# A change to a kernel

A Trainium2 kernel in raw Bass. Each change is traced through the code before it is run; then its result is given, and at the end why.

## The inputs

The reference program's inputs, by name, type and shape:

~~~text
x: float32 [32, 64, 1024]
itok_B_0_15: int32 [32]
L0_cond_weights: float32 [16, 64, 64]
L0_ffn_w_gate: float32 [8, 341, 128]
L0_ffn_w_up: float32 [8, 341, 128]
L0_ffn_w_down: float32 [8, 128, 341]
~~~

## The kernel

This version passes the check below. Parts that the changes do not touch are left out, as marked.

~~~python
from contextlib import ExitStack
import concourse.bass as bass
from concourse import mybir
ALU = mybir.AluOpType
ACT = mybir.ActivationFunctionType
F32 = mybir.dt.float32
F16 = mybir.dt.float16
I32 = mybir.dt.int32
AX = mybir.AxisListType
P = 128
TOK = 256
SUB = TOK // P
TRIPLES = [(1, 2, 3), (1, 4, 5), (1, 7, 6), (2, 4, 6), (2, 5, 7), (3, 4, 7), (3, 6, 5)]
GAM = (1, -1, 1, 1)
TAU = (-1, 1, -1, -1)
G2 = (-1, 1)
T2 = (-1, 1)
def octonion_signs():
    s = {(0, 0): 1}
    for i in range(1, 8):
        s[0, i] = 1
        s[i, 0] = 1
        s[i, i] = -1
    for a, b, c in TRIPLES:
        for x, y in ((a, b), (b, c), (c, a)):
            s[x, y] = 1
            s[y, x] = -1
    return [[s[i ^ k, i] for i in range(8)] for k in range(8)]
RHO = (1, 1, 1, 1, 1, 1, 1, -1)
KAPPA = (1, 1, 1, -1, 1, 1, 1, 1)
F_SIGN = {(0, 0): (1, 1, -1, 1), (0, 1): (1, -1, -1, -1), (1, 0): (-1, 1, 1, -1), (1, 1): (1, 1, -1, -1)}
def parity(n):
    return -1 if bin(n).count("1") % 2 else 1
def weight(*terms):
    return tuple(sorted(terms))
def plan():
    e = octonion_signs()
    part, q, pr, r = {}, {}, {}, {}
    for K in range(4):
        for p in range(4):
            a, b, c, d = e[K][p], e[K][p + 4], e[K + 4][p], e[K + 4][p + 4]
            A = K ^ p
            B = A + 4
# ... lines 44 to 51 left out
    for a in range(2):
        for b in range(2):
            X, Y = part[2 * a, 2 * b], part[2 * a, 2 * b + 1]
            Z, W = part[2 * a + 1, 2 * b], part[2 * a + 1, 2 * b + 1]
# ... lines 56 to 63 left out
    for K in range(4):
        for h in range(2):
            total = {}
            def add(w, f, i):
                for j, s in w:
                    total[j, i] = total.get((j, i), 0) + s * f
            def add_s(w, f, p):
                add(w, f, p)
                add(w, f * TAU[p], p + 4)
# ... lines 73 to 98 left out
def build(nc, x, cond, cond_w, w_gate, w_up, w_down, out):
    NB, C, D = x.shape
    H8, D8 = w_gate.shape[1], w_gate.shape[2]
    NT = NB * C // TOK
    BPT = TOK // C
    assert D8 == P and D == 8 * P and 2 * C == P and w_down.shape == (8, P, H8)
    WIN = [0, P, H8 - P]
    DUP = 2 * P - WIN[2]
    NQ = len(WIN)
    CHUNKS = [(K, w) for w in range(NQ) for K in range(4)]
    NC = len(CHUNKS)
    NU = NC // 2
    NR = 2 * NQ
    NOP = 14
    HALF = D // 2
    TOP = float(2 ** 12)
    Y_AFTER = {2: 0, 4: 1, 6: 2, 8: 3}
    Y_AFTER_FIRST = {6: 0, 7: 1, 8: 2, 9: 3}
    TURN_AFTER = {1: 0, 3: 1, 5: 2}
    Y_MAX_AFTER, Y_CHAIN_AFTER = 9, 10
    BACK_AFTER = (5, 7)
    LAST_OF_DVE = (1, 3)
    LAST_OF_POOL = tuple(k for k in range(NR) if k not in LAST_OF_DVE)
    G_AFTER = 9
    POOL_SLOTS = (6, 8)
    Y_PIECES = [slice(8, 14), slice(0, 4), slice(4, 8)]
# ... lines 125 to 129 left out
    NSLOT = len(slots)
    xr = x.rearrange("b c t -> (b c) t")
    outr = out.rearrange("b c t -> (b c) t")
    with ExitStack() as ctx:
        def sb(name, shape, dt):
            return ctx.enter_context(nc.sbuf_tensor(name, shape, dt))
        def sem(name):
            return ctx.enter_context(nc.semaphore(name))
# ... lines 138 to 154 left out
        ud_sb = sb("ud_sb", [P, 2, 2, P], F32)
        wd_sb = sb("wd_sb", [P, 2, 2, 2, P], F32)
# ... lines 157 to 161 left out
        ps = ctx.enter_context(nc.psum_tensor("ps", [P, 8, 512], F32))
# ... lines 163 to 176 left out
        def col(n, w=1):
            return small[:, n:n + w]
# ... lines 179 to 184 left out
        h_max1, h_all, h_pow, h_down, h_up, down_scale = col(23), col(24), col(25), col(26), col(27), col(28)
        warm = col(29)
        h_max = col(32, NC)
        Q_BANK, Y_BANK = 6, 7
        def bank_r(s, m):
            return ps[:, 3 * s + m, :].rearrange("p (h t) -> p h t", h=2)
        def bank_pr(s):
            return ps[:, 3 * s + 2, :].rearrange("p (m t) -> p m t", m=2)
        bank_q = ps[:, Q_BANK, :].rearrange("p (m t) -> p m t", m=2)
        def bank_y(T, r):
            n = [Y_BANK, 0, 1, 2][r] if isinstance(T, int) and T == 0 else Y_BANK
            return ps[:, n, :].rearrange("p (i t) -> p i t", i=2)
        total = ps[:, Q_BANK, 0:1]
        def bank_t(n):
            return ps[:, n, :].bitcast(F16).rearrange("p (j d) -> p j d", j=8)
        def down_banks(s):
            return {"c0": ps[:, 3 * s, :].rearrange("p (k o) -> p k o", k=4),
                    "c1": ps[:, 3 * s + 1, :].rearrange("p (k o) -> p k o", k=4),
                    "u0": ps[:, 3 * s + 2, :].rearrange("p (r h o) -> p r h o", r=2, h=2),
                    "u1": ps[:, Q_BANK + s, :].rearrange("p (r h o) -> p r h o", r=2, h=2)}
# ... lines 205 to 251 left out
        down_scale_ready = sem("down_scale_ready")
        h_hi_ready = sem("h_hi_ready")
        h_lo_ready = sem("h_lo_ready")
        pairs_ready = sem("pairs_ready")
        z_ready = sem("z_ready")
        z_ready_last = sem("z_ready_last")
        pairs_ready_last = sem("pairs_ready_last")
        z_hi_ready = sem("z_hi_ready")
        z_lo_ready = sem("z_lo_ready")
        parts_read = sem("parts_read")
        last_c_done = sem("last_c_done")
        last_u1_done = sem("last_u1_done")
        down_done = sem("down_done")
        ud_ready = sem("ud_ready")
        wd_ready = sem("wd_ready")
        c_added = sem("c_added")
        w_added = sem("w_added")
        o_ready = sem("o_ready")
        def rows_of(T):
            if isinstance(T, int) and T == NT - 1:
                return h_f_flat[:, 0:SUB * D].rearrange("p (s t) -> p s t", s=SUB)
            return o_sb[:]
        def wd_of(T, s):
            if isinstance(T, int) and (T, s) == (NT - 2, SUB - 1):
                return g_sb[:].rearrange("p a r (h o) -> p a r h o", h=2)
            return wd_sb[:]
        def round_buffer(T, k):
            if isinstance(T, int) and T == NT - 1 and k > 0:
                return x_in[:, k - 1].rearrange("p (r t) -> p r t", r=4) if k < 3 else y_f[:, 4 * k - 12:4 * k - 8]
            return z_f[:]
        def pair_up(eng, add, pairs, k):
            w, v = divmod(k, 2)
            for r0 in range(2):
                signs = [KAPPA[2 * a + 1 + 4 * v] * parity(r0) for a in range(2)]
                a_runs = [(slice(0, 2), signs[0])] if signs[0] == signs[1] else [
                    (slice(a, a + 1), signs[a]) for a in range(2)]
                for a, sign in a_runs:
                    c = 4 * w + 2 * a.start
                    n = a.stop - a.start
                    op = add(pairs[:, a, r0, :], h_f[:, c:c + 2 * n - 1:2, v, :],
                             h_f[:, c + 1:c + 2 * n:2, v, :], sign)
            return op
        def finish_round(add, dst, pairs):
            add(dst[:, 0:2], pairs[:, 0], pairs[:, 1], 1)
            return add(dst[:, 2:4], pairs[:, 0], pairs[:, 1], -1)
        def later(T):
            return not isinstance(T, int) or T > 0
        easy = [w for w, n in slots.items() if n >= 8 and len(w) == 2 and w[0][1] > 0]
        by_pool = [easy[-n:] for n in POOL_SLOTS]
        DVE_SLOTS = [NSLOT - 8 - n for n in POOL_SLOTS]
        g_blocks = []
        for (h, v), f in F_SIGN.items():
            for r in range(4):
                r1, r0 = divmod(r, 2)
                terms = [(4 * (h ^ v) + 2 * a + (r0 ^ (f[2 * a] != f[2 * a + 1])), f[2 * a] * (1, parity(r1))[a])
                         for a in range(2)]
                g_blocks.append((down_u[:, :, v, r, h, :], tuple(terms)))
        g_of_dve = [b for b in g_blocks if b[1][0][1] < 0 and b[1][1][1] < 0]
        g_of_pool = [b for b in g_blocks if b not in g_of_dve]
        def back_to_outputs(eng, T, s, r0, halves=range(2)):
            n = SUB * T + s
            if r0 == 0:
                eng.wait_ge(c_added, n + SUB + 1)
                eng.wait_ge(wd_ready, n + SUB + 1)
            o = rows_of(T)[:, s, :].rearrange("p (h a b o) -> p h a b o", h=2, a=2, b=2)
            for h in halves:
                for k0 in range(2):
                    signs = [RHO[4 * h + 2 * k1 + k0] * parity(k0 & r0) for k1 in range(2)]
                    k1_runs = [(slice(0, 2), signs[0])] if signs[0] == signs[1] else [
                        (slice(k1, k1 + 1), signs[k1]) for k1 in range(2)]
                    for k1, sign in k1_runs:
                        dst = o[:, h, k1, k0, :]
                        last = eng.tensor_tensor(dst, dst, wd_of(T, s)[:, k1, r0, h, :],
                                                 ALU.add if sign > 0 else ALU.subtract)
            return last
        block = ctx.enter_context(nc.Block())
        @block.sync
        def _(sp):
            def load_x(T):
                if later(T):
                    sp.wait_ge(y_done, 4 * T)
                sp.dma_start(x_in[:], xr[bass.ds(T * TOK, TOK), :].rearrange("(s p) t -> p s t", p=P)
                             ).then_inc(x_loaded, 16)
            def load_cond(T):
                for b in range(BPT):
                    h = b % 2
                    which = sp.value_load(idx_sb[0:1, bass.ds(T * BPT + b, 1)], min_val=0,
                                          max_val=cond_w.shape[0] - 1)
                    sp.dma_start(cond_bd[C * h:C * h + C, b // 2, C * h:C * h + C],
                                 cond_w[bass.ds(which, 1), :, :].rearrange("a c d -> (a c) d")
                                 ).then_inc(cond_loaded, 16)
            def load_residual(T):
                if isinstance(T, int) and T == NT - 1:
                    sp.wait_ge(h_lo_ready, NC * T + 4)
                    sp.wait_ge(z_lo_ready, NR * T + 3)
                elif later(T):
                    sp.wait_ge(out_stored, 16 * SUB * T)
                sp.dma_start(rows_of(T), xr[bass.ds(T * TOK, TOK), :].rearrange("(s p) t -> p s t", p=P)
                             ).then_inc(residual_loaded, 16)
            def store(T, s):
                sp.wait_ge(o_ready, SUB * T + s + 2)
                sp.dma_start(outr[bass.ds(T * TOK + s * P, P), :], rows_of(T)[:, s, :]).then_inc(out_stored, 16)
            sp.dma_start(idx_sb[:], cond.rearrange("(a b) -> a b", a=1)).then_inc(idx_loaded, 16)
            for w in range(NQ):
                sp.dma_start(raw[0][:, w], w_gate[:, WIN[w]:WIN[w] + P, :].rearrange("j o d -> o j d")
                             ).then_inc(gate_loaded[w], 16)
            load_x(0)
            sp.wait_ge(idx_loaded, 16)
            sp.wait_ge(cond_zeroed, 1)
            load_cond(0)
            for w in range(NQ):
                sp.dma_start(raw[1][:, w], w_up[:, WIN[w]:WIN[w] + P, :].rearrange("j o d -> o j d")
                             ).then_inc(up_loaded[w], 16)
            sp.dma_start(raw_down, w_down.rearrange("j o d -> o j d")).then_inc(down_loaded, 16)
            load_x(1)
            load_cond(1)
            sp.wait_ge(transposed, 3 * NQ)
            load_residual(0)
            load_x(2)
            load_cond(2)
            store(0, 0)
            with sp.Fori(2, NT - 1) as T:
                load_x(T + 1)
                load_cond(T + 1)
                store(T - 2, 1)
                load_residual(T - 1)
                store(T - 1, 0)
            store(NT - 3, 1)
            load_residual(NT - 2)
            load_residual(NT - 1)
            store(NT - 2, 0)
            store(NT - 2, 1)
            store(NT - 1, 0)
            for h in range(2):
                sp.wait_ge(o_ready, SUB * NT + h + 1)
                sp.dma_start(outr[bass.ds((NT - 1) * TOK + P, P), h * HALF:(h + 1) * HALF],
                             rows_of(NT - 1)[:, 1, h * HALF:(h + 1) * HALF]).then_inc(out_stored, 16)
            sp.wait_ge(out_stored, 16 * (SUB * NT + 1))
        @block.gpsimd
        def _(pool):
            pool.memset(ones[:], 1.0).then_inc(ones_set, 1)
            pool.memset(ones_w2[:], 1.0).then_inc(ones_set, 1)
            pool.memset(ident[:], 0.0).then_inc(ones_set, 1)
            pool.memset(cond_bd[:], 0.0).then_inc(cond_zeroed, 1)
            pool.wait_ge(ones_set, 3)
            pool.memset(ones_w2[0:DUP, :], 0.0).then_inc(ones_set, 1)
            pool.affine_select(out=ident[:], in_=ident[:], compare_op=ALU.not_equal, fill=1.0, base=0,
                               pattern=[[-1, P]], channel_multiplier=1).then_inc(ident_set, 1)
            def signed_add(dst, a, b, sign):
                return pool.tensor_tensor(dst, a, b, ALU.add if sign > 0 else ALU.subtract)
            def all_max(T, own_ready, own, everyone, done):
                pool.wait_ge(own_ready, T + 1)
                pool.sem_inc(reduce_due, 1)
                pool.partition_all_reduce(everyone, own, P, bass.bass_isa.ReduceOp.max).then_inc(done, 1)
            def all_max_h(T):
                all_max(T, h_max1_ready, h_max1, h_all, h_all_ready)
            def all_max_y(T):
                all_max(T, y_max_ready, y_max, y_all, y_all_ready)
            def sum_y(T):
                pool.wait_ge(y_copied, 4 * T + 4)
                if later(T):
                    pool.wait_ge(y_ready, 3 * T)
                for lo, hi in ((0, 1), (1, 2), (2, 4)):
                    signed_add(y_f[:, 8 + lo:8 + hi], y_f[:, lo:hi], y_f[:, 4 + lo:4 + hi], TAU[lo]
                               ).then_inc(y_summed, 1)
                pool.wait_ge(y_summed, 5 * T + 3)
                for b in range(2):
                    signed_add(y_f[:, 12 + b], y_f[:, 8 + 2 * b], y_f[:, 9 + 2 * b], T2[b]
                               ).then_inc(y_summed, 1)
            assert TAU[2] == TAU[3]
            def pairs(T, k):
                pool.wait_ge(h_ready, NC * T + 4 * (k // 2) + 4)
                pool.wait_ge(z_ready, NR * T + k + 1)
                pair_up(pool, signed_add, h_pairs, k).then_inc(pairs_ready, 1)
            def finish(T, k):
                pool.wait_ge(pairs_ready, NR * T + k + 1)
                pool.wait_ge(z_lo_ready, NR * T + k + 1)
                finish_round(signed_add, round_buffer(T, k), h_pairs).then_inc(z_ready, 1)
            def round_of_last_tile(k):
                T, i = NT - 1, LAST_OF_POOL.index(k)
                if k == 0:
                    pool.wait_ge(y_done, 4 * NT)
                    pool.wait_ge(y_ready, 3 * NT)
                    pool.wait_ge(z_lo_ready, NR * T + 1)
                pool.wait_ge(z_ready, NR * T + i + 1)
                pair_up(pool, signed_add, h_pairs, k).then_inc(pairs_ready, 1)
                pool.wait_ge(pairs_ready, NR * T + i + 1)
                finish_round(signed_add, round_buffer(T, k), h_pairs).then_inc(z_ready, 1)
            def back(T, s):
                back_to_outputs(pool, T, s, 0).then_inc(w_added, 1)
                pool.wait_ge(w_added, SUB * T + s + 1)
                back_to_outputs(pool, T, s, 1).then_inc(o_ready, 1)
            def first_rounds(T):
                pairs(T, 0)
                finish(T, 0)
                pairs(T, 1)
            def other_rounds(T):
                for k in range(1, NR):
                    finish(T, k)
                    if k + 1 < NR:
                        pairs(T, k + 1)
            def add_terms(dst, get, w):
                (ja, sa), (jb, sb_) = w
                return signed_add(dst, get(ja), get(jb), sb_) if sa > 0 else signed_add(dst, get(jb), get(ja), -1)
            def build_slots(m):
                t = table[m]
                pool.wait_ge(turned, NQ * (m + 1))
                for w in by_pool[m]:
                    add_terms(t[:, slots[w]], lambda j: t[:, j], w).then_inc(slots_by_pool, 1)
            def down_weights():
                pool.wait_ge(turned, 3 * NQ)
                pool.memset(down_t[0:DUP, NQ - 1], 0.0).then_inc(dup_zeroed, 1)
                pool.wait_ge(dup_zeroed, 1)
                for r0 in range(2):
                    signed_add(down_pairs[:, :, r0::2, :], down_t[:, :, 0::2, :], down_t[:, :, 1::2, :],
                               parity(r0)).then_inc(down_paired, 1)
                pool.wait_ge(down_paired, 2)
                for dst, w in g_of_pool:
                    add_terms(dst, lambda j: down_pairs[:, :, j, :], w).then_inc(down_g_ready, 1)
            pool.sem_inc(z_ready, 1)
            all_max_y(0)
# ... lines 473 to 478 left out
            all_max_h(0)
            first_rounds(0)
            with pool.Fori(1, NT - 1) as T:
                other_rounds(T - 1)
                sum_y(T + 1)
                all_max_y(T + 1)
                all_max_h(T)
                first_rounds(T)
            other_rounds(NT - 2)
            all_max_h(NT - 1)
            for k in LAST_OF_POOL:
                round_of_last_tile(k)
            back(NT - 2, 0)
        @block.scalar
        def _(act):
            def copy_y(T, r):
                act.wait_ge(y_done, 4 * T + r + 1)
                if later(T):
                    act.wait_ge(y_ready, 3 * T)
                act.activation(y_f[:, 2 * r:2 * r + 2, :], bank_y(T, r), ACT.Copy).then_inc(y_copied, 1)
            def y_hi(T, pieces=range(len(Y_PIECES))):
                act.wait_ge(y_chain, 4 * T + 4)
                act.wait_ge(y_summed, 5 * T + 5)
                if later(T):
                    act.wait_ge(products, 3 * NC * T)
                for ops in (Y_PIECES[i] for i in pieces):
                    act.activation(y_op[:, ops, 0, :], y_f[:, ops], ACT.Copy, scale=y_up
                                   ).then_inc(y_hi_ready, 1)
            def h_hi(T, c):
                if c == 0:
                    act.wait_ge(h_chain, 4 * (T + 1))
                    if not (isinstance(T, int) and T == NT - 1):
                        act.wait_ge(down_done, SUB * (T + 1))
                act.activation(h_op[:, c, :, 0, :], h_f[:, c], ACT.Copy, scale=h_up).then_inc(h_hi_ready, 1)
            def z_hi(T, k):
                if not (isinstance(T, int) and T == NT - 1):
                    act.wait_ge(z_ready, NR * T + k + 2)
                elif k in LAST_OF_POOL:
                    act.wait_ge(z_ready, NR * T + LAST_OF_POOL.index(k) + 2)
                else:
                    act.wait_ge(z_ready_last, LAST_OF_DVE.index(k) + 1)
                act.activation(z_op[:, k, 0], round_buffer(T, k), ACT.Copy, scale=h_up).then_inc(z_hi_ready, 1)
            def chunk(T, c):
# ... lines 522 to 538 left out
            def copy_down(T, sub_tiles=range(SUB)):
                for s in sub_tiles:
                    if isinstance(T, int) and (T, s) == (NT - 1, SUB - 1):
                        act.wait_ge(last_u1_done, 1)
                    else:
                        act.wait_ge(down_done, SUB * (T + 1) + s + 1)
                    act.wait_ge(down_scale_ready, T + 1)
                    act.wait_ge(wd_ready, SUB * T + s + SUB)
                    act.activation(ud_sb[:], down_banks(s)["u1"], ACT.Copy, scale=down_scale
                                   ).then_inc(ud_ready, 1)
            def turned_out(n, dst, w):
                act.wait_ge(transposed, n + 1)
                act.activation(dst, bank_t(w), ACT.Copy).then_inc(turned, 1)
            def sum_abs(n, src, size, dst):
                if n > 0:
                    act.wait_ge(abs_summed, n)
                act.activation(junk[:, 0:size], src, ACT.Abs, accum_out=dst).then_inc(abs_summed, 1)
# ... lines 556 to 561 left out
            def sum_abs_up(w):
                act.wait_ge(up_loaded[w], 16)
                sum_abs(NQ + w, raw[1][:, w].rearrange("p j d -> p (j d)"), 8 * P, abs_sum[1][:, w:w + 1])
# ... lines 565 to 578 left out
            for c in range(NC):
# ... lines 580 to 586 left out
                if c > max(TURN_AFTER):
# ... lines 588 to 590 left out
                    for (h, v, p), (_, w) in list(corr.items())[i:i + n]:
                        (j, eight), = w
                        act.activation(down_c[:, :, v, p, h, :], down_t[:, :, j, :], ACT.Copy, scale=float(eight)
                                       ).then_inc(down_c_ready, 1)
            act.wait_ge(down_c_ready, len(corr))
            act.wait_ge(down_g_ready, len(g_of_pool))
            act.wait_ge(down_g_ready_dve, len(g_of_dve))
            with act.Fori(1, NT - 1) as T:
                for c in range(NC):
# ... lines 600 to 618 left out
        def _(dve):
            counts = (8 * H8 * P,) * 3
            def signed_add(dst, a, b, sign):
                return dve.tensor_tensor(dst, a, b, ALU.add if sign > 0 else ALU.subtract)
            def scales(m):
                dve.wait_ge(total_ready, m + 1)
                for dst, f in ((scale[m], 1.0), (half[m], 0.5), (minus_half[m], -0.5)):
                    dve.tensor_scalar(dst, total, f / counts[m], None, ALU.mult).then_inc(scale_ready, 1)
            def ternary(m, dst, src, part=0):
                dve.wait_ge(scale_ready, 3 * (m + 1))
                dve.tensor_scalar(dst, src, minus_half[m], None, ALU.is_lt).then_inc(compared, 1)
                dve.wait_ge(compared, m + part + 1)
                dve.scalar_tensor_tensor(out=dst, in0=src, scalar=half[m], in1=dst, op0=ALU.is_gt,
                                         op1=ALU.subtract).then_inc(tern_ready, 1)
            def combine(dst, get, w):
                if len(w) == 1:
                    return dve.tensor_scalar(dst, get(w[0][0]), float(w[0][1]), None, ALU.mult)
                (ja, sa), (jb, sb_) = w
                if sa > 0:
                    return signed_add(dst, get(ja), get(jb), sb_)
                if sb_ > 0:
                    return signed_add(dst, get(jb), get(ja), -1)
                return dve.scalar_tensor_tensor(out=dst, in0=get(ja), scalar=-1.0, in1=get(jb), op0=ALU.mult,
                                                op1=ALU.subtract)
            def build_table(m):
                t = table[m]
                dve.wait_ge(turned, NQ * (m + 1))
                for w, s in slots.items():
                    if s >= 8 and w not in by_pool[m]:
                        combine(t[:, s], lambda j: t[:, j], w).then_inc(slots_built, 1)
            def y_scale(T):
                dve.wait_ge(y_copied, 4 * T + 4)
                dve.tensor_reduce(y_max, y_f[:, 0:8, :], AX.XY, ALU.max, apply_absolute_value=True
                                  ).then_inc(y_max_ready, 1)
            def power_of_two(T, all_ready, everyone, pow2, down, up, chain):
                dve.wait_ge(all_ready, T + 1)
                dve.tensor_scalar(everyone, everyone, 2.0 ** -100, None, ALU.max).then_inc(chain, 1)
                dve.wait_ge(chain, 4 * T + 1)
                dve.tensor_scalar(pow2.bitcast(I32), everyone.bitcast(I32), 0x7F800000, None, ALU.bitwise_and
                                  ).then_inc(chain, 1)
                dve.wait_ge(chain, 4 * T + 2)
                dve.tensor_scalar(down, pow2, 1.0 / TOP, None, ALU.mult).then_inc(chain, 1)
                dve.wait_ge(chain, 4 * T + 3)
                dve.reciprocal(up, down).then_inc(chain, 1)
            def y_power(T):
                power_of_two(T, y_all_ready, y_all, y_pow, y_down, y_up, y_chain)
            def h_power(T):
                power_of_two(T, h_all_ready, h_all, h_pow, h_down, h_up, h_chain)
                dve.wait_ge(h_chain, 4 * T + 4)
            def ffn_scales(T):
                dve.wait_ge(y_chain, 4 * T + 4)
                if later(T):
                    dve.wait_ge(h_ready, NC * T)
                dve.tensor_scalar(gate_scale, y_down, scale[0], None, ALU.mult).then_inc(ffn_scales_set, 1)
                dve.tensor_scalar(up_scale, y_down, scale[1], None, ALU.mult).then_inc(ffn_scales_set, 1)
            def y_lo(T, pieces):
                dve.wait_ge(y_chain, 4 * T + 4)
                for i in pieces:
                    ops = Y_PIECES[i]
                    dve.wait_ge(y_hi_ready, 3 * T + i + 1)
                    dve.scalar_tensor_tensor(out=y_op[:, ops, 1, :], in0=y_f[:, ops], scalar=y_up,
                                             in1=y_op[:, ops, 0, :], op0=ALU.mult, op1=ALU.subtract
                                             ).then_inc(y_ready, 1)
            def lo_part(dst, src, hi):
                return dve.scalar_tensor_tensor(out=dst, in0=src, scalar=h_up, in1=hi, op0=ALU.mult,
                                                op1=ALU.subtract)
            def h_lo(T, c):
                dve.wait_ge(h_hi_ready, NC * T + c + 1)
                lo_part(h_op[:, c, :, 1, :], h_f[:, c], h_op[:, c, :, 0, :]).then_inc(h_lo_ready, 1)
            def z_lo(T, k):
                dve.wait_ge(z_hi_ready, NR * T + k + 1)
                lo_part(z_op[:, k, 1], round_buffer(T, k), z_op[:, k, 0]).then_inc(z_lo_ready, 1)
            def split_h(w):
                for c in range(4 * w, 4 * w + 4):
                    h_lo(NT - 1, c)
            def split_z(w):
                for k in range(2 * w, 2 * w + 2):
                    z_lo(NT - 1, k)
            def split_window(w):
                split_h(w)
                split_z(w)
            def round_of_last_tile(k):
                i = LAST_OF_DVE.index(k)
                if i == 0:
                    dve.wait_ge(h_ready, NC * NT)
                    dve.wait_ge(y_done, 4 * NT)
                    dve.wait_ge(y_ready, 3 * NT)
                else:
                    dve.wait_ge(z_ready_last, i)
                pair_up(dve, signed_add, g_sb, k).then_inc(pairs_ready_last, 1)
                dve.wait_ge(pairs_ready_last, i + 1)
                finish_round(signed_add, round_buffer(NT - 1, k), g_sb).then_inc(z_ready_last, 1)
            def add_p(dst, bank, m, K):
                pm = p_sb[:, m:m + 1, :]
                if GAM[K] > 0:
                    return dve.tensor_tensor(dst, bank, pm.broadcast_to([P, 2, TOK]), ALU.add)
                signed_add(dst[:, 0], bank[:, 0], p_sb[:, m], 1)
                return signed_add(dst[:, 1], bank[:, 1], p_sb[:, m], -1)
            def chunk(T, c, with_max):
# ... lines 718 to 744 left out
                dve.scalar_tensor_tensor(out=h_f[:, c], in0=u_sb[:], scalar=up_scale, in1=g_sb[:, s],
                                         op0=ALU.mult, op1=ALU.mult).then_inc(h_ready, 1)
                if with_max:
                    dve.wait_ge(h_ready, n + 1)
                    dve.tensor_reduce(h_max[:, c:c + 1], h_f[:, c], AX.XY, ALU.max, apply_absolute_value=True
                                      ).then_inc(h_max_ready, 1)
            def h_max_of_chunks(tiles):
                dve.wait_ge(h_max_ready, NC * tiles)
                dve.tensor_reduce(h_max1, h_max, AX.X, ALU.max).then_inc(h_max1_ready, 1)
            def h_max_of_tile(T):
                dve.wait_ge(h_ready, NC * (T + 1))
                dve.tensor_reduce(h_max1, h_f[:], AX.XYZ, ALU.max, apply_absolute_value=True
                                  ).then_inc(h_max1_ready, 1)
            def set_down_scale(T):
                if later(T):
                    dve.wait_ge(wd_ready, SUB * (T + 1))
                dve.tensor_scalar(down_scale, h_down, scale[2], 0.25, ALU.mult, ALU.mult).then_inc(down_scale_ready, 1)
            def add_down(T, s):
                n = SUB * T + s
                banks = down_banks(s)
                if s == 0:
                    dve.wait_ge(residual_loaded, 16 * (T + 1))
                    dve.wait_ge(down_scale_ready, T + 1)
                the_last = isinstance(T, int) and (T, s) == (NT - 1, SUB - 1)
                if the_last:
                    dve.wait_ge(last_c_done, 1)
                else:
                    dve.wait_ge(down_done, n + SUB + 1)
                o = rows_of(T)[:, s, :].rearrange("p (h k o) -> p h k o", h=2, k=4)
                for h in range(2):
                    last = dve.scalar_tensor_tensor(out=o[:, h], in0=banks[f"c{h}"], scalar=down_scale,
                                                    in1=o[:, h], op0=ALU.mult, op1=ALU.add)
                last.then_inc(c_added, 1)
                if the_last:
                    dve.wait_ge(down_done, n + SUB + 1)
                dve.wait_ge(ud_ready, n + SUB + 1)
                if isinstance(T, int) and (T, s) == (NT - 2, SUB - 1):
                    dve.wait_ge(z_ready_last, len(LAST_OF_DVE))
                else:
                    dve.wait_ge(o_ready, n + 1)
                for k1 in range(2):
                    last = dve.scalar_tensor_tensor(out=wd_of(T, s)[:, k1], in0=banks["u0"], scalar=down_scale,
                                                    in1=ud_sb[:], op0=ALU.mult,
                                                    op1=ALU.subtract if k1 else ALU.add)
                last.then_inc(wd_ready, 1)
            dve.sem_inc(wd_ready, SUB)
            dve.sem_inc(c_added, SUB)
            dve.sem_inc(z_lo_ready, 1)
            dve.sem_inc(o_ready, 1)
            scales(0)
            ternary(0, tern[0], raw[0])
# ... lines 796 to 803 left out
            build_table(1)
            y_lo(0, range(1, len(Y_PIECES)))
            for c in range(NC):
                chunk(0, c, with_max=True)
# ... lines 808 to 810 left out
                if c == G_AFTER:
                    dve.wait_ge(down_paired, 2)
                    for dst, w in g_of_dve:
                        combine(dst, lambda j: down_pairs[:, :, j, :], w).then_inc(down_g_ready_dve, 1)
                if c == Y_MAX_AFTER:
                    y_scale(1)
                if c == Y_CHAIN_AFTER:
                    y_power(1)
            ffn_scales(1)
            h_max_of_chunks(1)
            h_power(0)
            set_down_scale(0)
            def back(T, s, r0):
                if r0 == 1:
                    dve.wait_ge(w_added, SUB * T + s + 1)
                back_to_outputs(dve, T, s, r0).then_inc(o_ready if r0 else w_added, 1)
            def tile(T):
                for c in range(NC):
                    chunk(T, c, with_max=False)
                    if c in BACK_AFTER and (not isinstance(T, int) or T > 1):
                        back(T - 2, SUB - 1, BACK_AFTER.index(c))
                    if c == Y_MAX_AFTER:
                        y_scale(T + 1)
                    if c == Y_CHAIN_AFTER:
                        y_power(T + 1)
                ffn_scales(T + 1)
                y_lo(T + 1, range(len(Y_PIECES)))
                h_max_of_tile(T)
                h_power(T)
                add_down(T - 1, 0)
                for r0 in range(2):
                    back(T - 1, 0, r0)
                add_down(T - 1, 1)
                set_down_scale(T)
            tile(1)
            with dve.Fori(2, NT - 1) as T:
                tile(T)
            for c in range(NC):
                chunk(NT - 1, c, with_max=True)
                if c in BACK_AFTER:
                    back(NT - 3, SUB - 1, BACK_AFTER.index(c))
            h_max_of_chunks(2)
            round_of_last_tile(1)
            h_power(NT - 1)
            round_of_last_tile(3)
            add_down(NT - 2, 0)
            split_window(0)
            split_window(1)
            split_h(2)
            split_z(2)
            add_down(NT - 2, 1)
            set_down_scale(NT - 1)
            dve.wait_ge(o_ready, SUB * (NT - 2) + 2)
            for r0 in range(2):
                back(NT - 2, 1, r0)
            add_down(NT - 1, 0)
            for r0 in range(2):
                back(NT - 1, 0, r0)
            add_down(NT - 1, 1)
            for h in range(2):
                back_to_outputs(dve, NT - 1, 1, 0, range(h, h + 1)).then_inc(w_added, 1)
                dve.wait_ge(w_added, SUB * NT + h)
                back_to_outputs(dve, NT - 1, 1, 1, range(h, h + 1)).then_inc(o_ready, 1)
        @block.tensor
        def _(pe):
            def sum_abs(m):
                pe.wait_ge(abs_summed, min(3 * m + 3, 7))
                if m < 2:
                    for w in range(NQ):
                        mm = pe.matmul(total, (ones_w2 if w == NQ - 1 else ones)[:], abs_sum[m][:, w:w + 1],
                                       start=(w == 0), stop=(w == NQ - 1))
                else:
                    mm = pe.matmul(total, ones[:], abs_sum[m], start=True, stop=True)
                mm.then_inc(total_ready, 1)
            def turn(m, w, bank):
                pe.wait_ge(tern_ready, m + 1 if m < 2 else 3 + w)
                for j in range(8):
                    src = tern[m][:, w, j, :] if m < 2 else tern_down[:, j, WIN[w]:WIN[w] + P]
                    mm = pe.transpose(bank_t(bank)[:, j, :], src, ident[:])
                mm.then_inc(transposed, 1)
            def y_round(T, r):
                if r == 0:
                    pe.wait_ge(x_loaded, 16 * (T + 1))
                    pe.wait_ge(cond_loaded, 16 * BPT * (T + 1))
                if later(T):
                    pe.wait_ge(y_copied, 4 * T + r)
                for i in range(2):
                    for s in range(SUB):
                        f = P * (2 * r + i)
                        mm = pe.matmul(bank_y(T, r)[:, i, P * s:P * s + P], x_in[:, s, f:f + P], cond_bd[:, s, :],
                                       start=True, stop=True)
                mm.then_inc(y_done, 1)
            def group(dst, m, terms):
                for i, (slot, q, op) in enumerate(terms):
                    for e in range(2):
                        mm = pe.matmul(dst, table[m][:, slot, q, :], y_op[:, op, e, :],
                                       start=(i == 0 and e == 0), stop=(i == len(terms) - 1 and e == 1))
                return mm
            def gate_up(T, c):
# ... lines 910 to 913 left out
                if c % 2 == 0:
                    if later(T) or c > 0:
                        pe.wait_ge(q_copied, u)
                    if c == 0 and later(T):
                        pe.wait_ge(ud_ready, SUB * (T - 1) + 1)
                    for m in range(2):
                        if m == 1 and c == 0 and not later(T):
                            pe.wait_ge(slots_built, sum(DVE_SLOTS))
                            pe.wait_ge(slots_by_pool, sum(POOL_SLOTS))
                        mm = group(bank_q[:, m], m, [(slots[wq[K // 2, b]], q, 12 + b) for b in range(2)])
                    mm.then_inc(q_done, 1)
                if c >= 2 or later(T):
                    pe.wait_ge(p_ready, n - 1)
                if c < 2 and later(T):
                    pe.wait_ge(wd_ready, SUB * (T - 1) + c + 1)
                for m in range(2):
                    mm = group(bank_pr(s)[:, m], m, [(slots[wpr[K, b][0]], q, 8 + wpr[K, b][1]) for b in range(2)])
                mm.then_inc(products, 1)
                if c == 0:
                    pe.wait_ge(y_ready, 3 * T + 3)
                if c < 2 and later(T):
                    pe.wait_ge(c_added, SUB * (T - 1) + c + 1)
                for m in range(2):
                    if c >= 2 or later(T):
                        pe.wait_ge(u_ready if m else g_ready, n - 1)
                    for h in range(2):
                        mm = group(bank_r(s, m)[:, h], m, [(slots[wr[h, K, p][0]], q, wr[h, K, p][1])
                                                           for p in range(4)])
                    mm.then_inc(products, 1)
            def down_products():
                for w in range(NQ):
                    for p in range(4):
                        for v in range(2):
                            for e in range(2):
                                for h in range(2):
                                    yield (2 * w + p // 2, False, f"c{h}", corr[h, v, p][0],
                                           h_op[:, 4 * w + p, v, e], down_c[:, w, v, p, h])
                    for v in range(2):
                        for e in range(2):
                            for r in range(4):
                                yield (2 * w + v, True, f"u{r // 2}", r % 2, z_op[:, 2 * w + v, e, r],
                                       down_u[:, w, v, r])
            products_of_down = list(down_products())
            by_bank = sorted(products_of_down, key=lambda x: ["c0", "c1", "u1", "u0"].index(x[2]))
            window_ends = [i for i, x in enumerate(products_of_down) if i + 1 == len(products_of_down)
                           or products_of_down[i + 1][0] // 2 > x[0] // 2]
            def down(T):
                done = NC * (T + 2) if not isinstance(T, int) else NC * min(T + 2, NT)
                T_int = T if isinstance(T, int) else None
                for s in range(SUB):
                    ordered = by_bank if (T_int, s) == (NT - 1, SUB - 1) else products_of_down
                    first = {bank: next(i for i, x in enumerate(ordered) if x[2] == bank)
                             for bank in ("c0", "c1", "u0", "u1")}
                    last = {x[2]: i for i, x in enumerate(ordered)}
                    banks = down_banks(s)
                    pe.wait_ge(u_ready, done - 1 + s)
                    if isinstance(T, int) and T == NT - 1:
                        if ordered is products_of_down:
                            pe.wait_ge(wd_ready, SUB * T + s + 1)
                        pe.wait_ge(ud_ready, SUB * T + s + 1)
                        pe.wait_ge(c_added, SUB * T + s + 1)
                    got = None
                    for i, (k, is_z, bank, place, operand, w) in enumerate(ordered):
                        if s == 0 and (k, is_z) != got:
                            got = (k, is_z)
                            if is_z:
                                pe.wait_ge(z_lo_ready, NR * T + k + 2)
                            else:
                                pe.wait_ge(h_lo_ready, NC * T + 2 * k + 2)
                        if ordered is by_bank and i == last["c1"] + 1:
                            pe.wait_ge(wd_ready, SUB * T + s + 1)
                        mm = pe.matmul(banks[bank][:, place], operand[:, P * s:P * s + P], w,
                                       start=(i == first[bank]), stop=(i == last[bank]), skip_group_check=True)
                        if T_int == NT - 2 and s == SUB - 1 and i in window_ends[:-1]:
                            mm.then_inc(parts_read, 1)
                        if ordered is by_bank and i == last["c1"]:
                            mm.then_inc(last_c_done, 1)
                        if ordered is by_bank and i == last["u1"]:
                            mm.then_inc(last_u1_done, 1)
                    mm.then_inc(down_done, 1)
            pe.sem_inc(down_done, SUB)
            pe.wait_ge(ones_set, 4)
            pe.wait_ge(ident_set, 1)
            sum_abs(0)
            for r in range(4):
                y_round(0, r)
            for w in range(NQ):
                turn(0, w, 3 + w)
            pe.wait_ge(scale_ready, 3)
            sum_abs(1)
            pe.wait_ge(scale_ready, 6)
            sum_abs(2)
# ... lines 1006 to 1012 left out
            for c in range(NC):
# ... lines 1014 to 1019 left out
                if c in Y_AFTER_FIRST:
                    pe.wait_ge(turned, 3 * NQ)
                    y_round(1, Y_AFTER_FIRST[c])
            pe.wait_ge(down_c_ready, len(corr))
            pe.wait_ge(down_g_ready, len(g_of_pool))
            pe.wait_ge(down_g_ready_dve, len(g_of_dve))
            with pe.Fori(1, NT - 1) as T:
                for c in range(NC):
                    gate_up(T, c)
                    if c in Y_AFTER:
                        if Y_AFTER[c] == 0:
                            pe.wait_ge(ud_ready, SUB * T)
                        y_round(T + 1, Y_AFTER[c])
                pe.wait_ge(y_copied, 4 * (T + 2))
# ... lines 1034 to 1038 left out
_INS = ["x", "itok_B_0_15", "L0_cond_weights", "L0_ffn_w_gate", "L0_ffn_w_up", "L0_ffn_w_down"]
def kernel(**inputs):
# ... lines 1041 to 1046 left out
    for name in _INS:
        a = _np.ascontiguousarray(inputs[name])
        arrays[f"in_{name}_dram"] = a
        args.append(nc.dram_tensor(f"in_{name}_dram", a.shape, _mybir.dt.from_np(a.dtype), kind="ExternalInput").ap())
    args.append(nc.dram_tensor("out_dram", inputs["x"].shape, F32, kind="ExternalOutput").ap())
# ... lines 1052 to 1055 left out
~~~

## The check

Each version is built for the chip and then run in the instruction-level simulator with its race detector on. The run must end, and the outputs must be finite and agree with the reference within bounds. A version can fail by a data race, a semaphore race, a deadlock, NaN or inf, wrong values, a read of memory that it has not written, or a refusal by the build. The simulator fills memory that was never written with NaN and refuses most reads of bytes that still belong to an earlier tile. The race detector takes semaphore waits and drains, with what follows from them, as order. Queue order serves between TensorE's matmuls and transposes, except in the row-tile case below; on another engine it does not order a compute instruction's write after an earlier compute instruction's read, whatever the distance. It also counts as data races, when nothing orders them, two engines on one PSUM bank and 32-partition quadrant, reads included; two matmuls from different row tiles of one tiling mode into one bank and quadrant; and two Pool instructions in which different Q7 cores both read or both write the same 16 partitions, the cores being counted from each operand's start partition. A wait on an engine's compute instruction covers its earlier compute instructions. Most reads of SBUF or PSUM bytes last written under another tensor's name are refused, padding included.

## Change 1, to the kernel above

~~~diff
--- before.py
+++ after.py
@@ -261,6 +261,10 @@
         parts_read = sem("parts_read")
         last_c_done = sem("last_c_done")
         last_u1_done = sem("last_u1_done")
+        last_u0_done = sem("last_u0_done")
+        w_added_by_pool = sem("w_added_by_pool")
+        o_ready_by_pool = sem("o_ready_by_pool")
+        last_wd_ready = sem("last_wd_ready")
         down_done = sem("down_done")
         ud_ready = sem("ud_ready")
         wd_ready = sem("wd_ready")
@@ -271,8 +275,9 @@
             if isinstance(T, int) and T == NT - 1:
                 return h_f_flat[:, 0:SUB * D].rearrange("p (s t) -> p s t", s=SUB)
             return o_sb[:]
+        LAST_U0_H1 = ps[:, Q_BANK, 0:2 * P].rearrange("p (r o) -> p r o", r=2)
         def wd_of(T, s):
-            if isinstance(T, int) and (T, s) == (NT - 2, SUB - 1):
+            if isinstance(T, int) and T >= NT - 2 and s == SUB - 1:
                 return g_sb[:].rearrange("p a r (h o) -> p a r h o", h=2)
             return wd_sb[:]
         def round_buffer(T, k):
@@ -310,7 +315,7 @@
         g_of_pool = [b for b in g_blocks if b not in g_of_dve]
         def back_to_outputs(eng, T, s, r0, halves=range(2)):
             n = SUB * T + s
-            if r0 == 0:
+            if r0 == 0 and len(halves) == 2:
                 eng.wait_ge(c_added, n + SUB + 1)
                 eng.wait_ge(wd_ready, n + SUB + 1)
             o = rows_of(T)[:, s, :].rearrange("p (h a b o) -> p h a b o", h=2, a=2, b=2)
@@ -349,7 +354,10 @@
                 sp.dma_start(rows_of(T), xr[bass.ds(T * TOK, TOK), :].rearrange("(s p) t -> p s t", p=P)
                              ).then_inc(residual_loaded, 16)
             def store(T, s):
-                sp.wait_ge(o_ready, SUB * T + s + 2)
+                if isinstance(T, int) and T == NT - 1:
+                    sp.wait_ge(o_ready_by_pool, 1)
+                else:
+                    sp.wait_ge(o_ready, SUB * T + s + 2)
                 sp.dma_start(outr[bass.ds(T * TOK + s * P, P), :], rows_of(T)[:, s, :]).then_inc(out_stored, 16)
             sp.dma_start(idx_sb[:], cond.rearrange("(a b) -> a b", a=1)).then_inc(idx_loaded, 16)
             for w in range(NQ):
@@ -381,11 +389,11 @@
             load_residual(NT - 1)
             store(NT - 2, 0)
             store(NT - 2, 1)
-            store(NT - 1, 0)
             for h in range(2):
-                sp.wait_ge(o_ready, SUB * NT + h + 1)
+                sp.wait_ge(o_ready, SUB * NT + h)
                 sp.dma_start(outr[bass.ds((NT - 1) * TOK + P, P), h * HALF:(h + 1) * HALF],
                              rows_of(NT - 1)[:, 1, h * HALF:(h + 1) * HALF]).then_inc(out_stored, 16)
+            store(NT - 1, 0)
             sp.wait_ge(out_stored, 16 * (SUB * NT + 1))
         @block.gpsimd
         def _(pool):
@@ -437,10 +445,10 @@
                 pair_up(pool, signed_add, h_pairs, k).then_inc(pairs_ready, 1)
                 pool.wait_ge(pairs_ready, NR * T + i + 1)
                 finish_round(signed_add, round_buffer(T, k), h_pairs).then_inc(z_ready, 1)
-            def back(T, s):
-                back_to_outputs(pool, T, s, 0).then_inc(w_added, 1)
-                pool.wait_ge(w_added, SUB * T + s + 1)
-                back_to_outputs(pool, T, s, 1).then_inc(o_ready, 1)
+            def back(T, s, r0_done, done):
+                back_to_outputs(pool, T, s, 0).then_inc(r0_done, 1)
+                pool.wait_ge(r0_done, SUB * T + s + 1 if r0_done is w_added else 1)
+                back_to_outputs(pool, T, s, 1).then_inc(done, 1)
             def first_rounds(T):
                 pairs(T, 0)
                 finish(T, 0)
@@ -488,7 +496,8 @@
             all_max_h(NT - 1)
             for k in LAST_OF_POOL:
                 round_of_last_tile(k)
-            back(NT - 2, 0)
+            back(NT - 2, 0, w_added, o_ready)
+            back(NT - 1, 0, w_added_by_pool, o_ready_by_pool)
         @block.scalar
         def _(act):
             def copy_y(T, r):
@@ -765,18 +774,12 @@
                 if s == 0:
                     dve.wait_ge(residual_loaded, 16 * (T + 1))
                     dve.wait_ge(down_scale_ready, T + 1)
-                the_last = isinstance(T, int) and (T, s) == (NT - 1, SUB - 1)
-                if the_last:
-                    dve.wait_ge(last_c_done, 1)
-                else:
-                    dve.wait_ge(down_done, n + SUB + 1)
+                dve.wait_ge(down_done, n + SUB + 1)
                 o = rows_of(T)[:, s, :].rearrange("p (h k o) -> p h k o", h=2, k=4)
                 for h in range(2):
                     last = dve.scalar_tensor_tensor(out=o[:, h], in0=banks[f"c{h}"], scalar=down_scale,
                                                     in1=o[:, h], op0=ALU.mult, op1=ALU.add)
                 last.then_inc(c_added, 1)
-                if the_last:
-                    dve.wait_ge(down_done, n + SUB + 1)
                 dve.wait_ge(ud_ready, n + SUB + 1)
                 if isinstance(T, int) and (T, s) == (NT - 2, SUB - 1):
                     dve.wait_ge(z_ready_last, len(LAST_OF_DVE))
@@ -820,6 +823,29 @@
             h_max_of_chunks(1)
             h_power(0)
             set_down_scale(0)
+            def last_down():
+                s, n = SUB - 1, SUB * NT - 1
+                banks = down_banks(s)
+                dve.wait_ge(last_c_done, 1)
+                o = rows_of(NT - 1)[:, s, :].rearrange("p (h k o) -> p h k o", h=2, k=4)
+                for h in range(2):
+                    last = dve.scalar_tensor_tensor(out=o[:, h], in0=banks[f"c{h}"], scalar=down_scale,
+                                                    in1=o[:, h], op0=ALU.mult, op1=ALU.add)
+                last.then_inc(c_added, 1)
+                dve.wait_ge(ud_ready, n + SUB + 1)
+                dve.wait_ge(c_added, n + SUB + 1)
+                for h in range(2):
+                    u0 = banks["u0"][:, :, 0, :] if h == 0 else LAST_U0_H1
+                    dve.wait_ge(last_u0_done, h + 1)
+                    for k1 in range(2):
+                        last = dve.scalar_tensor_tensor(out=wd_of(NT - 1, s)[:, k1, :, h, :], in0=u0,
+                                                        scalar=down_scale, in1=ud_sb[:, :, h, :], op0=ALU.mult,
+                                                        op1=ALU.subtract if k1 else ALU.add)
+                    last.then_inc(last_wd_ready, 1)
+                    dve.wait_ge(last_wd_ready, h + 1)
+                    back_to_outputs(dve, NT - 1, s, 0, range(h, h + 1)).then_inc(w_added, 1)
+                    dve.wait_ge(w_added, SUB * NT - 1 + h)
+                    back_to_outputs(dve, NT - 1, s, 1, range(h, h + 1)).then_inc(o_ready, 1)
             def back(T, s, r0):
                 if r0 == 1:
                     dve.wait_ge(w_added, SUB * T + s + 1)
@@ -864,13 +890,7 @@
             for r0 in range(2):
                 back(NT - 2, 1, r0)
             add_down(NT - 1, 0)
-            for r0 in range(2):
-                back(NT - 1, 0, r0)
-            add_down(NT - 1, 1)
-            for h in range(2):
-                back_to_outputs(dve, NT - 1, 1, 0, range(h, h + 1)).then_inc(w_added, 1)
-                dve.wait_ge(w_added, SUB * NT + h)
-                back_to_outputs(dve, NT - 1, 1, 1, range(h, h + 1)).then_inc(o_ready, 1)
+            last_down()
         @block.tensor
         def _(pe):
             def sum_abs(m):
@@ -954,7 +974,10 @@
                                 yield (2 * w + v, True, f"u{r // 2}", r % 2, z_op[:, 2 * w + v, e, r],
                                        down_u[:, w, v, r])
             products_of_down = list(down_products())
-            by_bank = sorted(products_of_down, key=lambda x: ["c0", "c1", "u1", "u0"].index(x[2]))
+            by_bank = sorted((x for x in products_of_down if x[2] != "u0"),
+                             key=lambda x: ["c0", "c1", "u1"].index(x[2]))
+            by_bank += [(k, is_z, f"u0_h{h}", (r, h), operand, w[:, h]) for h in range(2)
+                        for k, is_z, bank, r, operand, w in products_of_down if bank == "u0"]
             window_ends = [i for i, x in enumerate(products_of_down) if i + 1 == len(products_of_down)
                            or products_of_down[i + 1][0] // 2 > x[0] // 2]
             def down(T):
@@ -963,7 +986,7 @@
                 for s in range(SUB):
                     ordered = by_bank if (T_int, s) == (NT - 1, SUB - 1) else products_of_down
                     first = {bank: next(i for i, x in enumerate(ordered) if x[2] == bank)
-                             for bank in ("c0", "c1", "u0", "u1")}
+                             for bank in {x[2] for x in ordered}}
                     last = {x[2]: i for i, x in enumerate(ordered)}
                     banks = down_banks(s)
                     pe.wait_ge(u_ready, done - 1 + s)
@@ -980,9 +1003,15 @@
                                 pe.wait_ge(z_lo_ready, NR * T + k + 2)
                             else:
                                 pe.wait_ge(h_lo_ready, NC * T + 2 * k + 2)
+                        if ordered is by_bank and i == first["u0_h1"]:
+                            pe.wait_ge(ud_ready, SUB * (T + 1) + 1)
                         if ordered is by_bank and i == last["c1"] + 1:
                             pe.wait_ge(wd_ready, SUB * T + s + 1)
-                        mm = pe.matmul(banks[bank][:, place], operand[:, P * s:P * s + P], w,
+                        if isinstance(place, int):
+                            dst = banks[bank][:, place]
+                        else:
+                            dst = LAST_U0_H1[:, place[0]] if place[1] else banks["u0"][:, place[0], 0]
+                        mm = pe.matmul(dst, operand[:, P * s:P * s + P], w,
                                        start=(i == first[bank]), stop=(i == last[bank]), skip_group_check=True)
                         if T_int == NT - 2 and s == SUB - 1 and i in window_ends[:-1]:
                             mm.then_inc(parts_read, 1)
@@ -990,7 +1019,10 @@
                             mm.then_inc(last_c_done, 1)
                         if ordered is by_bank and i == last["u1"]:
                             mm.then_inc(last_u1_done, 1)
-                    mm.then_inc(down_done, 1)
+                        if ordered is by_bank and i in (last["u0_h0"], last["u0_h1"]):
+                            mm.then_inc(last_u0_done, 1)
+                    if ordered is products_of_down:
+                        mm.then_inc(down_done, 1)
             pe.sem_inc(down_done, SUB)
             pe.wait_ge(ones_set, 4)
             pe.wait_ge(ident_set, 1)
~~~

### Trace

1. The diff, hunk by hunk.
 - Four semaphores are added: `last_u0_done`, `w_added_by_pool`, `o_ready_by_pool`, `last_wd_ready`.
 - `LAST_U0_H1` views PSUM bank 6, columns 0..255, as (r, o). `wd_of` gives `g_sb` for (NT-1, 1) as well.
 - `back_to_outputs` skips its two waits when one half is asked for.
 - SP: the store of (NT-1, 0) waits on `o_ready_by_pool` and moves to the end. The half stores wait for 2NT+h.
 - Pool: `back` takes its semaphores as arguments, and (NT-1, 0) is added.
 - DVE: `add_down` loses its last-tile branches. `last_down` replaces `back(NT-1, 0, ...)`, `add_down(NT-1, 1)` and the half loop.
 - PE: `by_bank` splits u0 into `u0_h0` and `u0_h1`. It adds a wait on `ud_ready`, increments `last_u0_done`, and drops the last `down_done` increment.

2. `w_added`. Before the tail the tiles up to (NT-3, 1) give 2NT-4. Pool's `back(NT-2, 0)` gives 2NT-3 and waits for `SUB*T+s+1` = 2NT-3. DVE's `back(NT-2, 1, 0)` gives 2NT-2. In `last_down`, h=0 gives 2NT-1 against a wait of `SUB * NT - 1 + h` = 2NT-1; h=1 gives 2NT against 2NT. Pool's new call no longer touches this count, so neither wait can be met by another engine's increment.

3. `o_ready`. It starts at 1 and `back(NT-2, 1, 1)` brings it to 2NT-1. `last_down` brings it to 2NT and 2NT+1. SP waits for exactly these. `add_down(NT-1, 0)` waits for `n + 1` = 2NT-1, already reached by the DVE. `out_stored`: 2(NT-1) stores, two halves and one row store make 2NT+1, which equals the final wait.

4. `c_added` and `wd_ready`. Both start at 2 and become n+3 after `add_down` of n. For (NT-1, 0), n = 2NT-2, giving 2NT+1, exactly what Pool's `back_to_outputs(pool, NT-1, 0, 0)` waits for, with `len(halves) == 2`. `last_down` raises `c_added` to 2NT+2 and waits for n+SUB+1 = 2NT+2. It never raises `wd_ready` further. Does anyone need 2NT+2 there? `copy_down(NT-1, 1)` waits for 2NT-2+1+2 = 2NT+1, PE for 2NT. Nobody does.

5. Is the lost `down_done` increment missed? Its last value is now 2NT+1, after (NT-1, 0). `add_down(NT-1, 0)` and `copy_down(NT-1, 0)` wait for 2NT+1. `copy_down(NT-1, 1)` uses `last_u1_done`, and `last_down` uses `last_c_done` and `last_u0_done`. The printed waiters are all served. Part of the ACT tail is left out.

6. Bank 6. Its previous content is u1 of (NT-1, 0), written by PE and read by ACT into `ud_sb`. Can PE start `u0_h1` during that read? `pe.wait_ge(ud_ready, SUB * (T + 1) + 1)` is 2NT+1. `add_down` waits for `n + SUB + 1` on that semaphore, so copy n yields n+3, and (NT-1, 0) yields 2NT+1. The wait therefore covers the ACT read. The ACT copy itself needs `wd_ready` 2NT, given by `add_down(NT-2, 1)`, so it does not wait on the PE work behind it.

7. Other banks of s=1: c0=3, c1=4, u1=7, u0_h0=5, u0_h1=6. DVE reads 3 and 4 after `last_c_done` while PE writes 7, 5 or 6. ACT reads 7 after `last_u1_done` while PE writes 5 or 6. DVE reads 5 after `last_u0_done` 1 while PE writes 6, and 6 after 2. Bank 5's former reader is `add_down(NT-2, 1)`, giving `wd_ready` 2NT, which PE waits for at `last["c1"] + 1`, ahead of all u1 and u0 products. `add_down(NT-1, 0)` reads 0, 1, 2, which s=1 does not write. No bank has two engines on it.

8. Accumulation bits. As the Trainium skill's PSUM page states, `first_mm` clears the bits of the whole bank over the written quadrants, and a later matmul overwrites where a bit is clear. `u0_h0` starts once in bank 5; its r=1 columns then find clear bits. Bank 6 gets its own start at `first["u0_h1"]`, and its r=1 columns behave alike. Had both halves shared bank 5, reads would collide; they do not share it.

9. Shapes. `down_u[:, w, v, r]` is (h, o), so `w[:, h]` is [128, 128]. The destination `banks["u0"][:, place[0], 0]` and `LAST_U0_H1[:, place[0]]` are [128, 128]. `place[0]` is r%2, as the bank is u0. u1 keeps an int place. The c place is `corr[h, v, p][0]`, whose definition is left out; it indexes an axis of four. In `last_down` u0, `ud_sb[:, :, h, :]` and `wd_of(...)[:, k1, :, h, :]` are all [128, 2, 128]. One tensor operand is in PSUM and the output is in SBUF. `first` is now built from the names in `ordered`, so no key is missing.

10. `g_sb` reuse. `back(NT-2, 1, 1)` reads it on DVE, and `last_down` overwrites it. Queue order alone would not order this write. `dve.wait_ge(c_added, n + SUB + 1)` waits on a DVE instruction issued after those reads, which covers them. The same wait orders the c sums in `o` before `back_to_outputs`, whose own waits are skipped. h=1's writes against h=0's unfinished reads: columns h=1 against h=0, interleaved but disjoint bytes. `down_u` is likewise written in interleaved pieces by Pool and DVE without mutual waits in the initial version.

11. Inside one half: the writes of `g_sb` raise `last_wd_ready`, waited for at h+1. The r0=0 sums raise `w_added`, waited for before r0=1 touches the same `o`. Both read-after-writes on the DVE are closed by semaphores.

12. Pool's part. It reads `wd_sb` because s=0, and `last_down` writes only `g_sb`. It updates columns 0..1023 of `h_f_flat`, while DVE and the half stores use 1024..2047. Its r0=1 waits on `w_added_by_pool` 1. All operands start at partition 0 and lie in SBUF. The store waits for `o_ready_by_pool` 1, which covers the Pool sums and, through Pool's waits, the c sums.

13. `ud_sb`. `copy_down(NT-1, 1)` overwrites it after `wd_ready` 2NT+1, when `add_down(NT-1, 0)` has read it. `last_down` reads after `ud_ready` 2NT+2. The residual and `down_scale` were awaited in `add_down(NT-1, 0)`, on the same engine and earlier.

14. Can the tail cycle? PE s=1 needs `c_added` 2NT, `wd_ready` 2NT, `ud_ready` 2NT, then 2NT+1. The first three come from NT-2 work, the last from ACT after PE's s=0. DVE needs ACT's copies, and ACT needs `wd_ready` 2NT+1 from `add_down(NT-1, 0)`, which needs only the first copy. Pool needs DVE only. There is no cycle.

15. Weighing. Every count agrees, and the riskiest new accesses are the PE write of bank 6, closed by `pe.wait_ge(ud_ready, SUB * (T + 1) + 1)`, and the rewrite of `g_sb`, closed by the wait on `c_added`. The remaining doubt lies in left-out lines. The expectation is a pass.

Verdict before the run: it passes the check (chance of passing: 88 in 100).

### Result

The version passed the check.

## Why change 1 passed

A near version failed with a data race:

~~~text
PsumBankConflict: PSUM bank conflict (core 0): DVE READ(ps) and the earlier PE WRITE(ps) both use PSUM bank 5, partitions 0-31, and nothing orders them: the earlier instruction is PE instruction #6759 and engine DVE is only synchronized with PE instructions through #6735.
Prior Instruction I-5674 :  PE Matmult out=[dt.float32@ps_set+2944:[[4096, 128], [1, 128]]] in=[dt.float16@down_u_set+5504:[[6144, 128], [1, 128]], dt.float16@z_op_set+11648:[[12288, 128], [1, 128]]] start_tensor_calc=False stop_tensor_calc=True tile_size=(128, 128) tile_position=(0, 0)  update:S[last_u0_done]++1
[cut]
~~~

From that version to this one (the hunks that bear on the fault; 7 others are left out):

~~~diff
--- before.py
+++ after.py
@@ -274,6 +276,7 @@
                 return h_f_flat[:, 0:SUB * D].rearrange("p (s t) -> p s t", s=SUB)
             return o_sb[:]
+        LAST_U0_H1 = ps[:, Q_BANK, 0:2 * P].rearrange("p (r o) -> p r o", r=2)
         def wd_of(T, s):
-            if isinstance(T, int) and (T, s) == (NT - 2, SUB - 1):
+            if isinstance(T, int) and T >= NT - 2 and s == SUB - 1:
                 return g_sb[:].rearrange("p a r (h o) -> p a r h o", h=2)
             return wd_sb[:]
@@ -827,10 +834,10 @@
                 last.then_inc(c_added, 1)
                 dve.wait_ge(ud_ready, n + SUB + 1)
-                dve.wait_ge(o_ready, n + 1)
                 dve.wait_ge(c_added, n + SUB + 1)
                 for h in range(2):
+                    u0 = banks["u0"][:, :, 0, :] if h == 0 else LAST_U0_H1
                     dve.wait_ge(last_u0_done, h + 1)
                     for k1 in range(2):
-                        last = dve.scalar_tensor_tensor(out=wd_sb[:, k1, :, h, :], in0=banks["u0"][:, :, h, :],
+                        last = dve.scalar_tensor_tensor(out=wd_of(NT - 1, s)[:, k1, :, h, :], in0=u0,
                                                         scalar=down_scale, in1=ud_sb[:, :, h, :], op0=ALU.mult,
                                                         op1=ALU.subtract if k1 else ALU.add)
@@ -972,5 +977,5 @@
             by_bank = sorted((x for x in products_of_down if x[2] != "u0"),
                              key=lambda x: ["c0", "c1", "u1"].index(x[2]))
-            by_bank += [(k, is_z, bank, (r, h), operand, w[:, h]) for h in range(2)
+            by_bank += [(k, is_z, f"u0_h{h}", (r, h), operand, w[:, h]) for h in range(2)
                         for k, is_z, bank, r, operand, w in products_of_down if bank == "u0"]
             window_ends = [i for i, x in enumerate(products_of_down) if i + 1 == len(products_of_down)
@@ -982,5 +987,5 @@
                     ordered = by_bank if (T_int, s) == (NT - 1, SUB - 1) else products_of_down
                     first = {bank: next(i for i, x in enumerate(ordered) if x[2] == bank)
-                             for bank in ("c0", "c1", "u0", "u1")}
+                             for bank in {x[2] for x in ordered}}
                     last = {x[2]: i for i, x in enumerate(ordered)}
                     banks = down_banks(s)
@@ -999,7 +1004,12 @@
                             else:
                                 pe.wait_ge(h_lo_ready, NC * T + 2 * k + 2)
+                        if ordered is by_bank and i == first["u0_h1"]:
+                            pe.wait_ge(ud_ready, SUB * (T + 1) + 1)
                         if ordered is by_bank and i == last["c1"] + 1:
                             pe.wait_ge(wd_ready, SUB * T + s + 1)
-                        dst = banks[bank][:, place] if isinstance(place, int) else banks[bank][:, place[0], place[1]]
+                        if isinstance(place, int):
+                            dst = banks[bank][:, place]
+                        else:
+                            dst = LAST_U0_H1[:, place[0]] if place[1] else banks["u0"][:, place[0], 0]
                         mm = pe.matmul(dst, operand[:, P * s:P * s + P], w,
                                        start=(i == first[bank]), stop=(i == last[bank]), skip_group_check=True)
@@ -1010,5 +1020,5 @@
                         if ordered is by_bank and i == last["u1"]:
                             mm.then_inc(last_u1_done, 1)
-                        if ordered is by_bank and (i == (last["u1"] + last["u0"]) // 2 or i == last["u0"]):
+                        if ordered is by_bank and i in (last["u0_h0"], last["u0_h1"]):
                             mm.then_inc(last_u0_done, 1)
                     if ordered is products_of_down:
~~~

The place most exposed is the overlap the change is built for: DVE reads the h=0 half of u0 while PE still multiplies the h=1 half. In the near version both halves lay in bank 5. Its message names the PE write at `ps_set+2944`: 2944 = 5·512 + 384, the r=1, h=1 columns, carrying `last_u0_done`. DVE was synchronized only through #6735, and 6759 − 6735 = 24, the number of matmuls in one half (3 windows × 2 v × 2 e × 2 r). So DVE had only the first increment, and disjoint columns did not help: the rule, in the message and the Trainium skill's PSUM page, is per bank and quadrant.

This version sends h=1 to bank 6 by `LAST_U0_H1[:, place[0]] if place[1] else banks["u0"][:, place[0], 0]`. DVE reads it through `u0 = ... else LAST_U0_H1` after the second `last_u0_done`. Separate names `u0_h0` and `u0_h1` give each bank its own start and stop. Bank 6 held u1 of (NT-1, 0), which ACT reads. `pe.wait_ge(ud_ready, SUB * (T + 1) + 1)`, 2NT+1, holds PE until that copy is done. Without that wait: not run.

On a chip. No chip run of this version is shown, and a pass in the simulator leaves that open.

The trace in hindsight. The forecast was right. Steps 6 to 8 decided it: bank 5 is read only while PE writes bank 6, the `ud_ready` wait protects the earlier ACT read, and step 8 said a shared bank 5 would collide, which the near run shows. Recounted: `w_added` waits 2NT-1 and 2NT, `o_ready` 2NT and 2NT+1, `out_stored` 2NT+1 transfers. Steps 5 and 9 rested on left-out lines (ACT tail, `corr`), and step 6 takes the starting value of `ud_ready` from the wait in `add_down`; the pass settles these for the simulator. In step 10 the aside on `down_u` is precedent; the disjoint columns are what close the point.

To carry over. When a PSUM result is split so that one half is read while the other is still accumulated, check that the halves lie in different banks (or quadrants), that each has its own start, and that the borrowed bank's last reader is waited for.
